# A change to a kernel

A Trainium2 kernel in raw Bass. Each change is traced through the code before it is run; then its result is given, and at the end why.

## The inputs

From the reference program:

~~~python
kernel_name = 'mk_adaln_d1_jaxref_r2_6effe8'
~~~

The reference program's inputs, by name, type and shape:

~~~text
L0_attn_x: float32 [4, 2048, 512]
L0_attn_W_qkv: float32 [512, 1536]
L0_attn_b_qkv: float32 [1536]
L0_attn_W_proj: float32 [512, 512]
L0_attn_b_proj: float32 [512]
L0_ffn_attn_mask: bool [2048, 2048]
L0_ffn_Wg: float32 [512, 16]
L0_ffn_Wq: float32 [16, 512, 64]
L0_ffn_bq: float32 [16, 64]
L0_ffn_Wkv: float32 [16, 512, 128]
L0_ffn_bkv: float32 [16, 128]
L0_ffn_Wo: float32 [16, 64, 512]
L0_ffn_bo: float32 [512]
L0_ffn_ln_g: float32 [512]
L0_ffn_ln_b: float32 [512]
L0_c: float32 [4, 512]
L0_wmod: float32 [512, 3072]
~~~

## The kernel

This version passes the check below. Parts that the changes do not touch are left out, as marked.

~~~python
from contextlib import ExitStack
import concourse.bass as bass
from concourse import mybir
ALU = mybir.AluOpType
ACT = mybir.ActivationFunctionType
AX = mybir.AxisListType
F32 = mybir.dt.float32
F16 = mybir.dt.float16
BF16 = mybir.dt.bfloat16
P = 128
EPS = 1e-5
W_SCALE = 64.0
M_SCALE = 256.0
MASKED = -1e30
def wait_value(count):
    return max(count, 0) if isinstance(count, int) else count
def adaln_block_kernel(nc, x, w_qkv, b_qkv, w_proj, b_proj, ln_g, ln_b, c, w_mod, b_cols, rope, out):
    B, T, C = x.shape
    N_QKV = w_qkv.shape[1]
    HS = 32
    H = C // HS
    HG = P // HS
    NG = H // HG
    KC = C // P
    NT = T // P
    QC = 512
    TPC = QC // P
    NC_ = T // QC
    GW = HG * 3 * HS
    R = 3 * HS
    RM = R + 2
    SCALE = float(HS) ** -0.5
    STEPS = [(cq, kt) for cq in range(NC_) for kt in range(TPC * (cq + 1))]
    UNITS = [(qt, kc) for qt in range(NT) for kc in range(qt // TPC + 1)]
    NS = len(STEPS)
    assert len(UNITS) == NS
    PAIRS = [s for s, (cq, kt) in enumerate(STEPS) if kt < TPC * cq and kt % 2 == 0]
    NP = len(PAIRS)
    LEAVE = {cq: max(i for i, (q, _) in enumerate(STEPS) if q == cq) + 1 for cq in range(NC_ - 1)}
    LEAVE[NC_ - 1] = -1
    FAST = {"leave": 0, 0: 1, 1: 1, 2: 2, 3: 2, "norm": 2, "high": 3, "low": 4, "store": 5}
    LATE = {0: 2, 1: 2, 2: 3, 3: 3, "norm": 3, "high": 4, "low": 4, "store": 5}
    SLOW = {"leave": 0, 0: 1, 1: 2, 2: 3, 3: 4, "norm": 4, "high": 5, "low": 6, "store": 7}
    def leaving(s, stage, own):
        for cq, at in LEAVE.items():
            steps = LATE if cq == NC_ - 1 else FAST if own else SLOW
            if stage in steps and at + steps[stage] == s:
                return cq
        return None
    T0 = (NT - NT // 3 - 1) // 2
    HEAD_AT = {6 + 2 * k: k for k in range(NT)}
    OWN_AT = {start + 2 * k: TPC * cq + k for cq, start in enumerate((12, 20, 31)) for k in range(TPC)}
    def tail_at(g, first, last):
        if first:
            return {}
        if g < 2:
            return {s: g * T0 + k for k, s in enumerate((2, 8, 16, 24, 30))}
        if g == (2 if last else 3):
            return {s: 2 * T0 + k for k, s in enumerate((2, 8, 14, 20, 26, 30))}
        return {}
    def head_at(g, last):
        return HEAD_AT if g == 2 and not last else {}
    def own_at(g, last):
        return OWN_AT if g == NG - 1 and last else {}
    def product_load(s, tail, head):
        def width(s):
            cq, kt = STEPS[s]
            return (TPC - max(kt - TPC * cq, 0)) / TPC
        load = 4 * width(s)
        if s > 0:
            load += 4.2 * width(s - 1)
            if STEPS[s - 1][1] >= TPC * STEPS[s - 1][0]:
                load += 4.2 * width(s - 1)
        return load + 4.2 * (s - 3 in PAIRS) + 6 * (s in tail) + 2 * (s in head)
    def vector_load(s, tail, head):
        load = 2.4 * sum(leaving(s, part, False) is not None for part in range(TPC))
        load += sum(c * (s - at in tail) for at, c in ((0, 1.7), (2, 2.2), (4, 4), (6, 2.2), (8, 4)))
        return load + 2.7 * (s in head) + 2.2 * (s + 2 in head) + (s + 1 in head)
    def unit_plan(tail, head):
        fits = lambda r: [min(5, max(0, r * product_load(s, tail, head) - vector_load(s, tail, head))) for s in range(NS)]
        r = 0.0
        while sum(fits(r)) < NS * HG:
            r += 0.01
        plan, k, done = [], 0, 0.0
        for room in fits(r):
            done += room
            upto = min(NS * HG, k + 5, int(done + 0.5))
            plan.append([(i // HG, i % HG) for i in range(k, upto)])
            k = upto
        assert k == NS * HG
        return plan
    RING = NG * NS * HG + 2 * NT
    ot_d = nc.dram_tensor("attn_out_T", (B, P, NG, 2, T), F16, kind="Internal").ap()
    mod_d = nc.dram_tensor("modulation", (B, 8, C), F32, kind="Internal").ap()
    w16_d = nc.dram_tensor("w_qkv_halves", (P, 2, KC, N_QKV), F16, kind="Internal").ap()
    with ExitStack() as ctx:
        def sb(name, shape, dt):
            return ctx.enter_context(nc.sbuf_tensor(name, shape, dt))
        def sem(name):
            return ctx.enter_context(nc.semaphore(name))
        hT = sb("hT", [P, 2, KC, T], F16)
        wg = sb("wg", [P, 2, KC, GW], F16)
        wp16 = sb("wp16", [P, 2, KC, C], F16)
        qk = sb("qk", [P, 2, 2, HG, T], F16)
        v32 = sb("v32", [P, 2, NT, HG * HS], F32)
        prob = sb("prob", [P, 3, 2, 2, QC], F32)
        psum2 = sb("psum2", [P, 2, 2, QC], F32)
        bc = sb("bc", [P, 6, C], F32)
        bv = sb("bv", [P, HG * HS], F32)
        bqk = sb("bqk", [P, NG * 2], F32)
        turn = sb("turn", [P, 2, 2, QC], F32)
        xs = sb("xs", [P, 2, C], F32)
        wk = sb("wk", [P, 2, C], F32)
        x1 = sb("x1", [P, 2, C], F32)
        otin = sb("otin", [P, 2, NG, 2, 2 * P], F16)
        xr = sb("xr", [P, 2, QC], F32)
        xw = sb("xw", [P, 2, QC], F32)
        half = sb("half", [P, 2, 2, QC], F16)
        osum = sb("osum", [P, QC], F32)
        dsum = sb("dsum", [P, QC], F32)
        ot16 = sb("ot16", [P, 2, QC], F16)
        mpart = sb("mpart", [P, HG, NT, NC_], F32)
        nmax = sb("nmax", [P, HG * NT], F32)
        nm16 = sb("nm16", [P, 2, HG * NT], F16)
        mrow = sb("mrow", [P, P], F16)
        ident = sb("ident", [P, P], F32)
        ident16 = sb("ident16", [P, P], F16)
        identb = sb("identb", [P, P], BF16)
        mask_qk = sb("mask_qk", [P, P], BF16)
        mask_kq = sb("mask_kq", [P, P], BF16)
        ones = sb("ones", [P, HS], F32)
        cT = sb("cT", [P, KC, B], F32)
        eT = sb("eT", [P, KC, B], F32)
# ... lines 134 to 149 left out
        rows = qk[:].rearrange("p a b h t -> p (a b h t)").bitcast(F32)[0:B, KC * 6 * C:(KC * 6 + 8) * C].rearrange(
            "p (m n) -> p m n", n=C)
# ... lines 152 to 154 left out
        def tail_buffers(b, t):
            if isinstance(b, int) and b == B - 1 and t >= NT - TPC:
                i = t - (NT - TPC)
                return end_x[:, i, :], end_wk[:, i, :], end_x1[:, i, :]
            return xs[:, t % 2, :], wk[:, t % 2, :], x1[:, t % 2, :]
        NBK = 3
        ps_scores = [ctx.enter_context(nc.psum_tensor(f"ps_scores{i}", [P, QC], F32)) for i in range(NBK)]
        ps_out = ctx.enter_context(nc.psum_tensor("ps_out", [P, QC], F32))
        ps_den = ctx.enter_context(nc.psum_tensor("ps_den", [P, QC], F32))
        ring = [ctx.enter_context(nc.psum_tensor(f"ring{i}", [P, QC], F32)) for i in range(NBK)]
# ... lines 165 to 173 left out
        head_stat, head_rstd, head_norm, head_scaled, head_hi, head_done = (
            sem(n) for n in ("head_stat", "head_rstd", "head_norm", "head_scaled", "head_hi", "head_done"))
        qk_mm, v_mm, x_evac, v_evac, sin_done, turned, hi_done, lo_done = (
            sem(n) for n in ("qk_mm", "v_mm", "x_evac", "v_evac", "sin_done", "turned", "hi_done", "lo_done"))
        turn_ld = [sem(f"turn_ld{i}") for i in range(2)]
        stack_dma = [sem(f"stack_dma{i}") for i in range(2)]
        ring_full, ring_free = sem("ring_full"), sem("ring_free")
        max_split, max_turned, max_rows, max_dma = (
            sem(n) for n in ("max_split", "max_turned", "max_rows", "max_dma"))
        scores_done, exp_done, prob_used, pair_sum, pair_used = (
            sem(n) for n in ("scores_done", "exp_done", "prob_used", "pair_sum", "pair_used"))
        sums_left, recip_done, out_normed, out_hi, out_split, end_split = (
            sem(n) for n in ("sums_left", "recip_done", "out_normed", "out_hi", "out_split", "end_split"))
        tail_x_bias, tail_x1_sum, tail_stats1, tail_rstd1, tail_x1_shift, tail_stats2, tail_rstd2, tail_done = (
            sem(n) for n in ("tail_x_bias", "tail_x1_sum", "tail_stats1", "tail_rstd1", "tail_x1_shift",
                             "tail_stats2", "tail_rstd2", "tail_done"))
        def job_base(b):
            return NT // 2 if isinstance(b, int) and b == 0 else NT * b
        def ring_base(b):
            return NS * HG if isinstance(b, int) and b == 0 else NS * HG + RING * b - NT
        def ring_first(b):
            return ring_base(b if isinstance(b, int) and b == 0 else 1) % NBK
        assert RING % NBK == 0
        assert NC_ == 4 and NBK == 3
        def job(G, c, kind):
            return 2 * (NC_ * G + c) + kind
        def batches(body):
            for b in range(B - 1):
                body(b, first=b == 0, last=False)
            return body(B - 1, first=False, last=True)
        block = ctx.enter_context(nc.Block())
        @block.sync
        def _(sp):
            def load_x(b, t, to=None):
                if not isinstance(b, int):
                    sp.wait_ge(mod_st, 32)
                sp.dma_start(xs[:, t % 2, :] if to is None else to, x[b, t * P:(t + 1) * P, :]).then_inc(x_ld[t % 2], 16)
            def load_columns(b):
                with nc.allow_non_contiguous_dma(reason="a batch's columns of the modulation, 1024 words"):
                    for i in range(2):
                        sp.dma_start(colmod[:, i, :], mod_d[b, i, :].rearrange("(k p) -> p k", p=P)).then_inc(col_ld, 16)
            def load_group(g):
                sp.dma_start(wg[:].rearrange("p a k n -> p (a k) n"), w16_d[:, :, :, g * GW:(g + 1) * GW].rearrange(
                    "p a k n -> p (a k) n")).then_inc(wg_ld, 16)
                sp.dma_start(bv[:], b_qkv[g * GW + 2 * P:(g + 1) * GW].rearrange("(a n) -> a n", a=1).to_broadcast(
                    [P, P])).then_inc(wg_ld, 16)
# ... lines 220 to 227 left out
            for i, row in enumerate((b_proj, ln_g, ln_b)):
                sp.dma_start(prow[:, i, :], row.rearrange("(a n) -> a n", a=1).to_broadcast([B, C])).then_inc(row_ld, 16)
            sp.dma_start(bqk[:], b_cols).then_inc(rope_ld, 16)
            sp.wait_ge(wqkv_split, 1)
            sp.dma_start(w16_d, stage_w16).then_inc(w_st, 16)
            sp.wait_ge(mod_row, 1)
            sp.dma_start(mod_d[:, 0:2, :], rows[:, 0:2, :]).then_inc(mod_st, 16)
            sp.wait_ge(mod_st, 16)
            load_columns(0)
            for t in range(2, NT):
                sp.wait_ge(head_norm, t - 1)
                load_x(0, t)
                if t == 3:
                    sp.wait_ge(w_st, 16)
                    load_group(0)
                    sp.wait_ge(mod_row, 2)
                    sp.dma_start(mod_d[:, 2:8, :], rows[:, 2:8, :]).then_inc(mod_st, 16)
            sp.wait_ge(mod_st, 32)
            def load_turn(S):
                if S >= 2:
                    sp.wait_ge(turned, 2 * (S - 1))
                c = S % NC_
                sp.dma_start(turn[:, S % 2], rope[:, :, c * QC:(c + 1) * QC]).then_inc(turn_ld[S % 2], 16)
            def stack_halves(G, c, kind):
                j = job(G, c, kind)
                sp.wait_ge(lo_done, j + 1)
                for r, a in enumerate((0, 0, 1) if kind == 0 else (0, 1, 0)):
                    sp.dma_start(qk[r * HS:(r + 1) * HS, G % 2, kind, :, c * QC:(c + 1) * QC],
                                 half[:, kind, a, :]).then_inc(stack_dma[kind], 16)
            def qkv(G, before):
                for c in range(NC_):
                    if c > 0:
                        stack_halves(G, c - 1, 1)
                    if G < NG * B - 1 or c < NC_ - 1:
                        load_turn(NC_ * G + c + 1)
                    if c == 0 and before is not None:
                        maxima_rows(before, before % 2)
                    stack_halves(G, c, 0)
                stack_halves(G, NC_ - 1, 1)
            def maxima_rows(G, par):
                sp.wait_ge(max_rows, G + 1)
                for i in range(2):
                    sp.dma_start(qk[R + i:R + i + 1, par, 0, :, :].rearrange("p h (t q) -> p (h t) q", q=P),
                                 mrow[i * HG * NT:(i + 1) * HG * NT, :]).then_inc(max_dma, 16)
            def tail_loads(b, t, xs_use, count):
                Z = NT * b + t
                if t == 0:
                    sp.wait_ge(tail_done, wait_value(Z))
                    sp.wait_ge(mod_st, 32)
                    sp.dma_start(bc[:], mod_d[b, 2:8, :].rearrange("(a m) n -> a m n", a=1).to_broadcast(
                        [P, 6, C])).then_inc(bc_ld, 16)
                if t % TPC == 0:
# ... lines 280 to 288 left out
            def store_out(b, t):
                sp.wait_ge(tail_done, NT * b + t + 1)
                sp.wait_ge(mod_st, 32)
                sp.dma_start(out[b, t * P:(t + 1) * P, :], tail_buffers(b, t)[2]).then_inc(out_dma[t % 2], 16)
            def end_attention(t):
                sp.wait_ge(tail_stats1, NT * (B - 1) + t - 2)
                sp.dma_start(otin[:, t // 2 % 2, 0:NG - 1], ot_d[B - 1, :, 0:NG - 1, :, t * P:(t + 2) * P]).then_inc(
                    ot_ld[t // 2 % 2], 16)
            def body(b, first, last):
                for g in range(NG):
                    if last and g == NG - 1:
                        maxima_rows(NG * b + g, g % 2)
                    else:
                        qkv(NG * b + g + 1, NG * b + g)
                    if not (last and g >= NG - 2):
                        sp.wait_ge(v_evac, NC_ * (NG * b + g + 2))
                        load_group((g + 2) % NG)
                    tail, head, own = tail_at(g, first, last), head_at(g, last), own_at(g, last)
                    for s in range(NS):
                        cq = leaving(s, "store", bool(own))
                        if cq == NC_ - 1 and g == 0 and not first:
                            store_ot(b - 1, NG - 1, cq)
                        elif cq is not None and not (cq == NC_ - 1 and g == 0):
                            store_ot(b, g - (cq == NC_ - 1), cq)
                        if s + 2 in tail:
                            t = tail[s + 2]
                            Z = NT * (b - 1) + t
                            if t < 2 or (t < 2 * T0 + 2 and t >= 2 * T0 and not last):
                                tail_loads(b - 1, t, head_norm, NT * (b + 1 + (t > 1)))
                            else:
                                tail_loads(b - 1, t, tail_done, Z - 1)
                        if s - 9 in tail:
# ... lines 321 to 325 left out
                        if own and s == NS - 2:
# ... lines 327 to 330 left out
                            end_attention(NT - TPC)
                        if s == 0 and head:
                            load_columns(b + 1)
                        if s + 5 in head:
                            t = head[s + 5]
                            if t >= 2 or first:
                                sp.wait_ge(head_norm, NT * (b + 1) + t - 1)
                            elif t == 0:
                                sp.wait_ge(tail_done, NT * (b - 1) + 2 * T0)
                            load_x(b + 1, t)
            def store_ot(b, g, cq):
                sp.wait_ge(out_split, NC_ * (NG * b + g) + cq + 1)
                sp.wait_ge(mod_st, 32)
                sp.dma_start(ot_d[b, :, g, :, cq * QC:(cq + 1) * QC], ot16[:]).then_inc(ot_dma, 16)
            load_turn(0)
            qkv(0, None)
            load_group(1)
            batches(body)
# ... lines 349 to 354 left out
        def _(pool):
# ... lines 356 to 372 left out
            def inv_std(dst, src):
                pool.tensor_tensor(vare[:, 0, :], src[:, 1:2], eps_t[:], ALU.add)
                pool.drain()
                return pool.tensor_tensor(dst, vare[:, 0, :], neg_half[:], ALU.pow)
            def head_tile(b, t):
                pool.wait_ge(head_stat, NT * b + t + 1)
                inv_std(rstd[:, t % 2, :], mv[:, t % 2, :]).then_inc(head_rstd, 1)
            def sines(G, c, kind):
                j = job(G, c, kind)
                S = NC_ * G + c
                pool.wait_ge(turn_ld[S % 2], 16 * (S // 2 + 1))
                pool.wait_ge(x_evac, j + 1)
                pool.tensor_tensor(xw[:, j % 2, :], xw[:, j % 2, :], turn[:, S % 2, 1, :], ALU.mult).then_inc(sin_done, 1)
            def head_low(b, t):
                pool.wait_ge(head_hi, NT * b + t + 1)
                pool.tensor_tensor(hT[:, 1, :, t * P:(t + 1) * P], x1[:, t % 2, :].rearrange("p (k q) -> p k q", k=KC),
                                   hT[:, 0, :, t * P:(t + 1) * P], ALU.subtract).then_inc(head_done, 1)
            def add_pair(G, j):
                s = PAIRS[j]
                for p in range(2):
                    pool.wait_ge(exp_done, HG * (NS * G + s + 1) + 2 * p + 2)
                    pool.wait_ge(pair_used, wait_value(NP * G + j))
                    pool.tensor_tensor(psum2[:, p], prob[:, s % 3, p], prob[:, (s + 1) % 3, p],
                                       ALU.add).then_inc(pair_sum, 1)
            def out_norm(G, cq):
                pool.wait_ge(recip_done, TPC * (NC_ * G + cq + 1))
                pool.tensor_tensor(osum[:], osum[:], dsum[:], ALU.mult).then_inc(out_normed, 1)
            def out_low(G, cq):
                pool.wait_ge(out_hi, NC_ * G + cq + 1)
                pool.tensor_tensor(ot16[:, 1, :], osum[:], ot16[:, 0, :],
                                   ALU.subtract).then_inc(out_split, 1)
            def tail_x(b, t, job):
                if t == 0:
                    pool.wait_ge(bc_ld, 16 * (b + 1))
                x_, _, _ = tail_buffers(b, t)
                pool.wait_ge(x_ld[t % 2], 16 * (job + 1))
                pool.tensor_tensor(x_, x_, bc[:, 1, :], ALU.add).then_inc(tail_x_bias, 1)
            def tail_stage(b, t, stage, use, job):
                Z = NT * b + t
                i = t % 2
                if stage == 0:
                    tail_x(b, t, job)
                    pool.drain()
                    pool.wait_ge(ring_free, use + 1)
                    pool.wait_ge(out_dma[i], 16 * (NT // 2 * b + t // 2))
                    pool.tensor_tensor(x1[:, i, :], wk[:, i, :], xs[:, i, :], ALU.add).then_inc(tail_x1_sum, 1)
                elif stage == 1:
                    tail_inverse1(b, t)
                elif stage == 3:
                    tail_inverse2(b, t)
                pool.drain()
            def tail_inverse1(b, t):
                pool.wait_ge(tail_stats1, NT * b + t + 1)
                inv_std(rstd[:, t % 2, :], mv[:, t % 2, :]).then_inc(tail_rstd1, 1)
                x_, _, x1_ = tail_buffers(b, t)
                pool.tensor_tensor(x_, x1_, bc[:, 5, :], ALU.add).then_inc(tail_x1_shift, 1)
            def tail_inverse2(b, t):
                pool.drain()
                pool.wait_ge(tail_stats2, NT * b + t + 1)
                inv_std(rstd2[:, t % 2, :], mv2[:, t % 2, :]).then_inc(tail_rstd2, 1)
# ... lines 433 to 445 left out
            def body(b, first, last):
# ... lines 447 to 449 left out
                for g in range(NG):
                    G = NG * b + g
                    nxt = not (last and g == NG - 1)
                    if nxt:
                        for c in range(NC_):
                            for kind in range(2):
                                sines(G + 1, c, kind)
                    pool.drain()
                    tail, head, own = tail_at(g, first, last), head_at(g, last), own_at(g, last)
                    plan = unit_plan(tail, head)
                    uses = {}
                    for s in range(NS):
                        if nxt:
                            n += len(plan[s])
                        if s in tail:
                            uses[tail[s]] = ring_base(b) + n
                        n += (s in tail) + (s in head) + (s in own)
                        if s - 1 in PAIRS and nxt:
                            add_pair(G, PAIRS.index(s - 1))
# ... lines 469 to 499 left out
        def _(act):
# ... lines 501 to 518 left out
            def leave_qk(G, g, c, kind):
                j = job(G, c, kind)
                act.wait_ge(qk_mm, j + 1)
                act.wait_ge(lo_done, wait_value(j - 1))
                bias = bqk[:, 2 * g + kind:2 * g + kind + 1]
                for lo in (0, P // 2):
                    hi = P // 2 - lo
                    act.activation(xw[lo:lo + P // 2, j % 2, :], ps_scores[kind][hi:hi + P // 2, :], ACT.Identity,
                                   bias=bias[hi:hi + P // 2, :], scale=1.0 / W_SCALE)
                act.activation(xr[:, j % 2, :], ps_scores[kind][:, :], ACT.Identity, bias=bias,
                               scale=1.0 / W_SCALE).then_inc(x_evac, 1)
            def high(G, c, kind):
                j = job(G, c, kind)
                act.wait_ge(turned, j + 1)
                act.wait_ge(stack_dma[kind], 48 * (NC_ * G + c))
                act.copy(half[:, kind, 0, :], xr[:, j % 2, :]).then_inc(hi_done, 1)
            def qkv(G, g, before):
                for c in range(NC_):
                    leave_qk(G, g, c, 0)
                    if c > 0:
                        high(G, c - 1, 1)
                    leave_qk(G, g, c, 1)
                    if c == 0 and before is not None:
                        maxima(before)
                    high(G, c, 0)
                high(G, NC_ - 1, 1)
            def maxima(G):
                act.wait_ge(max_turned, G + 1)
                act.wait_ge(max_dma, 32 * G)
                act.copy(mrow[:], ring[0][:, 0:P // 2].bitcast(F16)).then_inc(max_rows, 1)
            act.wait_ge(rope_ld, 16)
            qkv(0, 0, None)
            def body(b, first, last):
                for g in range(NG):
                    G = NG * b + g
# ... lines 554 to 558 left out
                    for s, (cq, kt) in enumerate(STEPS):
                        w = QC - P * max(kt - TPC * cq, 0)
                        S = NS * G + s
                        for h in range(HG):
                            p = h // 2
                            act.wait_ge(scores_done, HG * S + h + 1)
                            act.wait_ge(prob_used, wait_value(S - 2 if s >= 3 else NS * G))
                            if s < 3:
                                act.wait_ge(pair_sum, wait_value(2 * NP * G))
# ... lines 568 to 582 left out
            def head_high(b, t):
                act.wait_ge(head_scaled, NT * (b - 1) + t + 1)
                act.copy(hT[:, 0, :, t * P:(t + 1) * P],
                         x1[:, t % 2, :].rearrange("p (k q) -> p k q", k=KC)).then_inc(head_hi, 1)
            def leave(G, cq):
                last_step = NS * G + max(i for i, (q, _) in enumerate(STEPS) if q == cq)
                act.wait_ge(prob_used, last_step + 1)
                act.wait_ge(out_split, wait_value(NC_ * G + cq))
                act.copy(dsum[:], ps_den[:])
                act.copy(osum[:], ps_out[:]).then_inc(sums_left, 1)
            def out_high(G, cq):
                act.wait_ge(out_normed, NC_ * G + cq + 1)
                act.wait_ge(ot_dma, wait_value(16 * (NC_ * G + cq)))
                act.copy(ot16[:, 0, :], osum[:]).then_inc(out_hi, 1)
            batches(body)
        @block.vector
        def _(dve):
            def head_stats(b, t, job):
                dve.wait_ge(x_ld[t % 2], 16 * (job + 1))
                dve.wait_ge(head_rstd, wait_value(NT * b + t - 1))
                dve.bn_stats(stats[:, t % 2, :], xs[:, t % 2, :])
                dve.drain()
                dve.bn_aggr(mv[:, t % 2, :], stats[:, t % 2, :]).then_inc(head_stat, 1)
            def head_normed(b, t):
                dve.wait_ge(head_rstd, NT * b + t + 1)
                dve.tensor_scalar(wk[:, t % 2, :], xs[:, t % 2, :], mv[:, t % 2, 0:1], rstd[:, t % 2, :],
                                  ALU.subtract, ALU.mult).then_inc(head_norm, 1)
# ... lines 610 to 672 left out
            def cosines(G, c, kind):
                j = job(G, c, kind)
                S = NC_ * G + c
                dve.wait_ge(turn_ld[S % 2], 16 * (S // 2 + 1))
                dve.wait_ge(x_evac, j + 1)
                dve.tensor_tensor(xr[:, j % 2, :], xr[:, j % 2, :], turn[:, S % 2, 0, :], ALU.mult)
            def turned_sum(G, c, kind):
                j = job(G, c, kind)
                dve.drain()
                dve.wait_ge(sin_done, j + 1)
                dve.tensor_tensor(xr[:, j % 2, :], xr[:, j % 2, :], xw[:, j % 2, :], ALU.add).then_inc(turned, 1)
            def low(G, c, kind):
                j = job(G, c, kind)
                dve.wait_ge(hi_done, j + 1)
                dve.tensor_tensor(half[:, kind, 1, :], xr[:, j % 2, :], half[:, kind, 0, :], ALU.subtract).then_inc(lo_done, 1)
            def leave_v(G, c):
                dve.wait_ge(v_mm, NC_ * G + c + 1)
                bias = bv[:].rearrange("p (o n) -> p o n", o=1).to_broadcast([P, TPC, P])
                dve.scalar_tensor_tensor(v32[:, G % 2, TPC * c:TPC * (c + 1), :],
                                         ps_scores[2][:].rearrange("p (t n) -> p t n", t=TPC), 1.0 / W_SCALE, bias,
                                         ALU.mult, ALU.add).then_inc(v_evac, 1)
            def qkv(G):
                for c in range(NC_):
                    cosines(G, c, 0)
                    turned_sum(G, c, 0)
                    cosines(G, c, 1)
                    low(G, c, 0)
                    turned_sum(G, c, 1)
                    leave_v(G, c)
                    low(G, c, 1)
            def unit_max(h, u, use, n):
                qt, kc = UNITS[u]
                w = min(QC, P * (qt + 1) - QC * kc)
                dve.wait_ge(ring_full, use + 1)
                dve.tensor_reduce(mpart[:, h, qt, kc:kc + 1], ring[n % NBK][:, 0:w], AX.X, ALU.max).then_inc(ring_free, 1)
            def maxima(G):
                dve.drain()
                dve.wait_ge(max_turned, wait_value(G))
                dve.tensor_reduce(nmax[:], mpart[:].rearrange("p h t k -> p (h t) k"), AX.X, ALU.max, negate=True)
                dve.drain()
                dve.tensor_scalar(nm16[:, 0, :], nmax[:], 1.0 / M_SCALE, None, ALU.mult)
                dve.drain()
                dve.scalar_tensor_tensor(nm16[:, 1, :], nmax[:], 1.0 / M_SCALE, nm16[:, 0, :], ALU.mult,
                                         ALU.subtract).then_inc(max_split, 1)
            def out_reciprocal(G, cq, part):
                dve.wait_ge(sums_left, NC_ * G + cq + 1)
                cols = slice(part * P, (part + 1) * P)
                dve.reciprocal(dsum[:, cols], dsum[:, cols]).then_inc(recip_done, 1)
            def out_parts(G, g, s, parts, first, own):
                for part in parts:
                    cq = leaving(s, part, own)
                    if cq is not None and not (cq == NC_ - 1 and g == 0 and first):
                        out_reciprocal(G - (cq == NC_ - 1), cq, part)
            def tail_product(b, t, use, n):
                dve.wait_ge(ring_full, use + 1)
                if t >= 2:
                    dve.wait_ge(tail_done, NT * b + t - 1)
                dve.tensor_tensor(wk[:, t % 2, :], ring[n % NBK][:, :], bc[:, 0, :], ALU.mult).then_inc(ring_free, 1)
            def tail_stage(b, t, stage):
                Z = NT * b + t
                i = t % 2
                if stage == 1:
                    dve.wait_ge(tail_x1_sum, Z + 1)
                    dve.bn_stats(stats[:, i, :], x1[:, i, :])
                    dve.drain()
                    dve.bn_aggr(mv[:, i, :], stats[:, i, :]).then_inc(tail_stats1, 1)
                elif stage == 2:
                    dve.wait_ge(tail_rstd1, Z + 1)
                    dve.scalar_tensor_tensor(wk[:, i, :], x1[:, i, :], mv[:, i, 0:1], bc[:, 2, :], ALU.subtract, ALU.mult)
                    dve.drain()
                    dve.scalar_tensor_tensor(wk[:, i, :], wk[:, i, :], rstd[:, i, :], bc[:, 3, :], ALU.mult, ALU.add)
                    dve.drain()
                elif stage == 3:
                    dve.bn_stats(stats[:, i, :], wk[:, i, :])
                    dve.drain()
                    dve.bn_aggr(mv2[:, i, :], stats[:, i, :]).then_inc(tail_stats2, 1)
                else:
                    tail_third(b, t)
            def tail_first(b, t, use, n):
                x_, wk_, x1_ = tail_buffers(b, t)
                Z = NT * b + t
# ... lines 754 to 765 left out
            def tail_second(b, t):
                _, wk_, x1_ = tail_buffers(b, t)
                i = t % 2
                dve.wait_ge(tail_rstd1, NT * b + t + 1)
                dve.scalar_tensor_tensor(wk_, x1_, mv[:, i, 0:1], bc[:, 2, :], ALU.subtract, ALU.mult)
                dve.drain()
                dve.scalar_tensor_tensor(wk_, wk_, rstd[:, i, :], bc[:, 3, :], ALU.mult, ALU.add)
                dve.drain()
                dve.bn_stats(stats[:, i, :], wk_)
                dve.drain()
                dve.bn_aggr(mv2[:, i, :], stats[:, i, :]).then_inc(tail_stats2, 1)
            def tail_third(b, t):
                x_, wk_, x1_ = tail_buffers(b, t)
                i = t % 2
                dve.wait_ge(tail_rstd2, NT * b + t + 1)
                dve.wait_ge(tail_x1_shift, NT * b + t + 1)
                dve.scalar_tensor_tensor(wk_, wk_, mv2[:, i, 0:1], bc[:, 4, :], ALU.subtract, ALU.mult)
                dve.drain()
                dve.scalar_tensor_tensor(x1_, wk_, rstd2[:, i, :], x_, ALU.mult, ALU.add).then_inc(tail_done, 1)
            for t in range(2, NT):
                head_stats(0, t, t // 2)
                dve.wait_ge(turn_done, t - 1)
                head_normed(0, t)
            qkv(0)
            for u in range(NS):
                for h in range(HG):
                    unit_max(h, u, HG * u + h, HG * u + h)
            maxima(0)
            def body(b, first, last):
                jobs = job_base(b)
                base = ring_base(b)
                n = 0
                bank0 = ring_first(b)
                for g in range(NG):
                    G = NG * b + g
                    nxt = not (last and g == NG - 1)
                    if nxt:
                        qkv(G + 1)
                    tail, head, own = tail_at(g, first, last), head_at(g, last), own_at(g, last)
                    plan = unit_plan(tail, head)
                    for s in range(NS):
                        units = plan[s] if nxt else []
                        for u, h in units[:2]:
                            unit_max(h, u, base + n, bank0 + n)
                            n += 1
                        for stage in range(1, 5):
                            if s - 2 * stage in tail:
                                tail_stage(b - 1, tail[s - 2 * stage], stage)
                        if s + 1 in head:
                            head_normed(b + 1, head[s + 1])
                        out_parts(G, g, s, (0, 2), first, bool(own))
                        for u, h in units[2:3]:
                            unit_max(h, u, base + n, bank0 + n)
                            n += 1
                        if s + 2 in head:
                            first_job = jobs if first else jobs + T0
                            head_stats(b + 1, head[s + 2], first_job + head[s + 2] // 2)
                        out_parts(G, g, s, (1, 3), first, bool(own))
                        for u, h in units[3:]:
                            unit_max(h, u, base + n, bank0 + n)
                            n += 1
                        if s in tail:
                            tail_product(b - 1, tail[s], base + n, bank0 + n)
                            n += 1
# ... lines 830 to 842 left out
            n = batches(body)
            dve.wait_ge(sums_left, NC_ * NG * B)
            dve.wait_ge(ot_dma, 16 * (NC_ * NG * B - 1))
            for part in range(TPC):
# ... lines 847 to 852 left out
                dve.drain()
                dve.tensor_tensor(ot16[:, 1, cols], osum[:, cols], ot16[:, 0, cols], ALU.subtract).then_inc(end_split, 1)
            for t in range(NT - TPC, NT + 2):
                if t < NT:
# ... lines 857 to 863 left out
        def _(pe):
# ... lines 865 to 872 left out
            def head_turn(b, t, use, n):
                pe.wait_ge(head_norm, NT * b + t + 1)
                pe.wait_ge(ring_free, wait_value(use - NBK + 1))
                for k in range(KC):
                    mm = pe.transpose(ring[n % NBK][:, k * P:(k + 1) * P], wk[:, t % 2, k * P:(k + 1) * P], ident[:])
                mm.then_inc(ring_full, 1)
            def turn_maxima(G):
                pe.wait_ge(max_split, G + 1)
                pe.transpose(ring[0][:, 0:P // 2].bitcast(F16), nm16[:].rearrange("p a n -> p (a n)"),
                             ident16[:]).then_inc(max_turned, 1)
            def qkv(G, before):
                pe.wait_ge(wg_ld, 32 * (G + 1))
                for c in range(NC_):
                    for kind in range(2):
                        qk_job(G, c, kind)
                    if c == 0 and before is not None:
                        turn_maxima(before)
                    v_job(G, c)
            def qk_job(G, c, kind):
                if c > 0:
                    pe.wait_ge(x_evac, job(G, c - 1, kind) + 1)
                i = 0
                for a, w in ((0, 0), (0, 1), (1, 0)):
                    for k in range(KC):
                        mm = pe.matmul(ps_scores[kind][:, :], wg[:, w, k, kind * P:(kind + 1) * P],
                                       hT[:, a, k, c * QC:(c + 1) * QC], start=(i == 0), stop=(i == 3 * KC - 1))
                        i += 1
                mm.then_inc(qk_mm, 1)
            def v_job(G, c):
                if c > 0:
                    pe.wait_ge(v_evac, NC_ * G + c)
                for t in range(TPC * c, TPC * (c + 1)):
                    i = 0
                    for a, w in ((0, 0), (0, 1), (1, 0)):
                        for k in range(KC):
                            mm = pe.matmul(ps_scores[2][:, (t % TPC) * P:(t % TPC + 1) * P], hT[:, a, k, t * P:(t + 1) * P],
                                           wg[:, w, k, 2 * P:3 * P], start=(i == 0), stop=(i == 3 * KC - 1))
                            i += 1
                mm.then_inc(v_mm, 1)
# ... lines 912 to 943 left out
            def scores(G, par, s, h):
                cq, kt = STEPS[s]
                q0 = P * max(kt - TPC * cq, 0)
                w = QC - q0
                diag = kt >= TPC * cq
                k = HG * s + h
                pe.wait_ge(exp_done, wait_value(HG * NS * G + (k - NBK + 1 if k >= NBK else 0)))
                mm = pe.matmul(ps_scores[k % NBK][:, 0:w], qk[0:RM, par, 1, h, kt * P:(kt + 1) * P],
                               qk[0:RM, par, 0, h, cq * QC + q0:(cq + 1) * QC], start=True, stop=not diag)
                if diag:
                    mm = pe.matmul(ps_scores[k % NBK][:, 0:P], identb[:], mask_kq[:], start=False, stop=True)
                mm.then_inc(scores_done, 1)
            def values(G, par, s, paired):
                cq, kt = STEPS[s]
                q0 = P * max(kt - TPC * cq, 0)
                if kt == 0:
                    pe.wait_ge(sums_left, wait_value(NC_ * G + cq))
                pe.wait_ge(exp_done, HG * (NS * G + s + 1))
                for h in range(HG):
                    mm = pe.matmul(ps_out[h * HS:(h + 1) * HS, q0:QC], v32[:, par, kt, h * HS:(h + 1) * HS],
                                   prob[:, s % 3, h // 2, h % 2, 0:QC - q0], start=kt == 0,
                                   stop=kt == TPC * (cq + 1) - 1)
                if kt < TPC * cq and paired:
                    mm.then_inc(prob_used, 1)
# ... lines 968 to 996 left out
            def body(b, first, last):
# ... lines 998 to 1000 left out
                for g in range(NG):
                    G = NG * b + g
# ... lines 1003 to 1044 left out
_INS = ["L0_attn_x", "L0_attn_W_qkv", "L0_attn_b_qkv", "L0_attn_W_proj", "L0_attn_b_proj", "L0_ffn_ln_g",
        "L0_ffn_ln_b", "L0_c", "L0_wmod"]
def rope_tables(T, HS, HG):
    import numpy as np
    pos = np.arange(T, dtype=np.float32)[:, None]
    i = np.arange(1, HS // 2 + 1, dtype=np.float32)[None]
    theta = np.float32(1.0) / np.float32(10000.0) ** (np.float32(2.0) * (i - np.float32(1.0)) / np.float32(HS))
    ang = (pos * theta).T
    cos, sin = (np.repeat(f(ang), HG, axis=0) for f in (np.cos, np.sin))
    return np.stack([np.concatenate([cos, cos]), np.concatenate([-sin, sin])], axis=1).astype(np.float32)
def by_kind(a, NG, HG, HS):
    import numpy as np
    lead = a.shape[:-1]
    heads = a.reshape(lead + (NG, HG, 3, HS)).swapaxes(-3, -2)
    turned = heads[..., 0:2, :, :].reshape(lead + (NG, 2, HG, HS // 2, 2))
    turned = np.moveaxis(turned, (-3, -2, -1), (-1, -2, -3)).reshape(lead + (NG, 2, HG * HS))
    plain = heads[..., 2:3, :, :].reshape(lead + (NG, 1, HG * HS))
    return np.concatenate([turned, plain], axis=-2).reshape(a.shape)
def kernel(**inputs):
# ... lines 1064 to 1075 left out
    for name, value in named:
        a = _np.ascontiguousarray(value)
        arrays[f"in_{name}_dram"] = a
        args.append(nc.dram_tensor(f"in_{name}_dram", a.shape, _mybir.dt.from_np(a.dtype), kind="ExternalInput").ap())
    out = nc.dram_tensor("out_0_dram", inputs["L0_attn_x"].shape, _mybir.dt.float32, kind="ExternalOutput").ap()
# ... lines 1081 to 1084 left out
~~~

## The check

Each version is built for the chip and then run in the instruction-level simulator with its race detector on. The run must end, and the outputs must be finite and agree with the reference within bounds. A version can fail by a data race, a semaphore race, a deadlock, NaN or inf, wrong values, a read of memory that it has not written, or a refusal by the build. The simulator fills memory that was never written with NaN and refuses most reads of bytes that still belong to an earlier tile. The race detector takes semaphore waits and drains, with what follows from them, as order. Queue order serves between TensorE's matmuls and transposes, except in the row-tile case below; on another engine it does not order a compute instruction's write after an earlier compute instruction's read, whatever the distance. It also counts as data races, when nothing orders them, two engines on one PSUM bank and 32-partition quadrant, reads included; two matmuls from different row tiles of one tiling mode into one bank and quadrant; and two Pool instructions in which different Q7 cores both read or both write the same 16 partitions, the cores being counted from each operand's start partition. A wait on an engine's compute instruction covers its earlier compute instructions. Most reads of SBUF or PSUM bytes last written under another tensor's name are refused, padding included.

## Change 1, to the kernel above

~~~diff
--- before.py
+++ after.py
@@ -38,9 +38,9 @@
     NP = len(PAIRS)
     LEAVE = {cq: max(i for i, (q, _) in enumerate(STEPS) if q == cq) + 1 for cq in range(NC_ - 1)}
     LEAVE[NC_ - 1] = -1
-    FAST = {"leave": 0, 0: 1, 1: 1, 2: 2, 3: 2, "norm": 2, "high": 3, "low": 4, "store": 5}
-    LATE = {0: 2, 1: 2, 2: 3, 3: 3, "norm": 3, "high": 4, "low": 4, "store": 5}
-    SLOW = {"leave": 0, 0: 1, 1: 2, 2: 3, 3: 4, "norm": 4, "high": 5, "low": 6, "store": 7}
+    FAST = {"leave": 0, "spread": 0, "recip": 1, "rows": 1, "norm": 2, "high": 3, "low": 4, "store": 5}
+    LATE = {"high": 2, "low": 3, "store": 4}
+    SLOW = {"leave": 0, "spread": 0, "recip": 2, "rows": 3, "norm": 5, "high": 6, "low": 7, "store": 8}
     def leaving(s, stage, own):
         for cq, at in LEAVE.items():
             steps = LATE if cq == NC_ - 1 else FAST if own else SLOW
@@ -73,7 +73,7 @@
                 load += 4.2 * width(s - 1)
         return load + 4.2 * (s - 3 in PAIRS) + 6 * (s in tail) + 2 * (s in head)
     def vector_load(s, tail, head):
-        load = 2.4 * sum(leaving(s, part, False) is not None for part in range(TPC))
+        load = 0.5 * (leaving(s, "recip", False) is not None)
         load += sum(c * (s - at in tail) for at, c in ((0, 1.7), (2, 2.2), (4, 4), (6, 2.2), (8, 4)))
         return load + 2.7 * (s in head) + 2.2 * (s + 2 in head) + (s + 1 in head)
     def unit_plan(tail, head):
@@ -92,6 +92,7 @@
     RING = NG * NS * HG + 2 * NT
     ot_d = nc.dram_tensor("attn_out_T", (B, P, NG, 2, T), F16, kind="Internal").ap()
     mod_d = nc.dram_tensor("modulation", (B, 8, C), F32, kind="Internal").ap()
+    rows_d = nc.dram_tensor("sum_inverses", (HG, QC), F32, kind="Internal").ap()
     w16_d = nc.dram_tensor("w_qkv_halves", (P, 2, KC, N_QKV), F16, kind="Internal").ap()
     with ExitStack() as ctx:
         def sb(name, shape, dt):
@@ -118,6 +119,7 @@
         half = sb("half", [P, 2, 2, QC], F16)
         osum = sb("osum", [P, QC], F32)
         dsum = sb("dsum", [P, QC], F32)
+        dense = sb("dense", [P, QC // HS], F32)
         ot16 = sb("ot16", [P, 2, QC], F16)
         mpart = sb("mpart", [P, HG, NT, NC_], F32)
         nmax = sb("nmax", [P, HG * NT], F32)
@@ -182,6 +184,7 @@
             sem(n) for n in ("max_split", "max_turned", "max_rows", "max_dma"))
         scores_done, exp_done, prob_used, pair_sum, pair_used = (
             sem(n) for n in ("scores_done", "exp_done", "prob_used", "pair_sum", "pair_used"))
+        dense_ld, rows_st, rows_ld = (sem(n) for n in ("dense_ld", "rows_st", "rows_ld"))
         sums_left, recip_done, out_normed, out_hi, out_split, end_split = (
             sem(n) for n in ("sums_left", "recip_done", "out_normed", "out_hi", "out_split", "end_split"))
         tail_x_bias, tail_x1_sum, tail_stats1, tail_rstd1, tail_x1_shift, tail_stats2, tail_rstd2, tail_done = (
@@ -258,11 +261,16 @@
                 for c in range(NC_):
                     if c > 0:
                         stack_halves(G, c - 1, 1)
+                    if c == 1 and before is not None:
+                        load_inverses(before, NC_ - 1)
                     if G < NG * B - 1 or c < NC_ - 1:
                         load_turn(NC_ * G + c + 1)
                     if c == 0 and before is not None:
+                        spread_sums(before, NC_ - 1)
                         maxima_rows(before, before % 2)
                     stack_halves(G, c, 0)
+                    if c == 0 and before is not None:
+                        store_inverses(before, NC_ - 1)
                 stack_halves(G, NC_ - 1, 1)
             def maxima_rows(G, par):
                 sp.wait_ge(max_rows, G + 1)
@@ -305,6 +313,13 @@
                         load_group((g + 2) % NG)
                     tail, head, own = tail_at(g, first, last), head_at(g, last), own_at(g, last)
                     for s in range(NS):
+                        cq = leaving(s, "spread", bool(own))
+                        if cq is not None:
+                            spread_sums(NG * b + g, cq)
+                        cq = leaving(s, "rows", bool(own))
+                        if cq is not None:
+                            store_inverses(NG * b + g, cq)
+                            load_inverses(NG * b + g, cq)
                         cq = leaving(s, "store", bool(own))
                         if cq == NC_ - 1 and g == 0 and not first:
                             store_ot(b - 1, NG - 1, cq)
@@ -338,6 +353,19 @@
                             elif t == 0:
                                 sp.wait_ge(tail_done, NT * (b - 1) + 2 * T0)
                             load_x(b + 1, t)
+            def spread_sums(G, cq):
+                sp.wait_ge(sums_left, NC_ * G + cq + 1)
+                with nc.allow_non_contiguous_dma(reason="one of 32 equal rows a head, 64 B a partition"):
+                    for h in range(HG):
+                        sp.dma_start(dense[h * HS:(h + 1) * HS, :],
+                                     dsum[h * HS:h * HS + 1, :].rearrange("o (j i) -> o j i", j=HS)).then_inc(dense_ld, 16)
+            def store_inverses(G, cq):
+                sp.wait_ge(recip_done, NC_ * G + cq + 1)
+                sp.dma_start(rows_d.rearrange("h (j i) -> (h j) i", j=HS), dense[:]).then_inc(rows_st, 16)
+            def load_inverses(G, cq):
+                sp.wait_ge(rows_st, 16 * (NC_ * G + cq + 1))
+                sp.dma_start(dsum[:], rows_d.rearrange("h (o q) -> h o q", o=1).to_broadcast([HG, HS, QC])).then_inc(
+                    rows_ld, 16)
             def store_ot(b, g, cq):
                 sp.wait_ge(out_split, NC_ * (NG * b + g) + cq + 1)
                 sp.wait_ge(mod_st, 32)
@@ -395,7 +423,7 @@
                     pool.tensor_tensor(psum2[:, p], prob[:, s % 3, p], prob[:, (s + 1) % 3, p],
                                        ALU.add).then_inc(pair_sum, 1)
             def out_norm(G, cq):
-                pool.wait_ge(recip_done, TPC * (NC_ * G + cq + 1))
+                pool.wait_ge(rows_ld, 16 * (NC_ * G + cq + 1))
                 pool.tensor_tensor(osum[:], osum[:], dsum[:], ALU.mult).then_inc(out_normed, 1)
             def out_low(G, cq):
                 pool.wait_ge(out_hi, NC_ * G + cq + 1)
@@ -454,6 +482,8 @@
                         for c in range(NC_):
                             for kind in range(2):
                                 sines(G + 1, c, kind)
+                            if c == 2:
+                                out_norm(G, NC_ - 1)
                     pool.drain()
                     tail, head, own = tail_at(g, first, last), head_at(g, last), own_at(g, last)
                     plan = unit_plan(tail, head)
@@ -691,9 +721,11 @@
                 dve.scalar_tensor_tensor(v32[:, G % 2, TPC * c:TPC * (c + 1), :],
                                          ps_scores[2][:].rearrange("p (t n) -> p t n", t=TPC), 1.0 / W_SCALE, bias,
                                          ALU.mult, ALU.add).then_inc(v_evac, 1)
-            def qkv(G):
+            def qkv(G, before):
                 for c in range(NC_):
                     cosines(G, c, 0)
+                    if c == 0 and before is not None:
+                        out_reciprocal(before, NC_ - 1)
                     turned_sum(G, c, 0)
                     cosines(G, c, 1)
                     low(G, c, 0)
@@ -714,15 +746,9 @@
                 dve.drain()
                 dve.scalar_tensor_tensor(nm16[:, 1, :], nmax[:], 1.0 / M_SCALE, nm16[:, 0, :], ALU.mult,
                                          ALU.subtract).then_inc(max_split, 1)
-            def out_reciprocal(G, cq, part):
-                dve.wait_ge(sums_left, NC_ * G + cq + 1)
-                cols = slice(part * P, (part + 1) * P)
-                dve.reciprocal(dsum[:, cols], dsum[:, cols]).then_inc(recip_done, 1)
-            def out_parts(G, g, s, parts, first, own):
-                for part in parts:
-                    cq = leaving(s, part, own)
-                    if cq is not None and not (cq == NC_ - 1 and g == 0 and first):
-                        out_reciprocal(G - (cq == NC_ - 1), cq, part)
+            def out_reciprocal(G, cq):
+                dve.wait_ge(dense_ld, 16 * HG * (NC_ * G + cq + 1))
+                dve.reciprocal(dense[:], dense[:]).then_inc(recip_done, 1)
             def tail_product(b, t, use, n):
                 dve.wait_ge(ring_full, use + 1)
                 if t >= 2:
@@ -786,7 +812,7 @@
                 head_stats(0, t, t // 2)
                 dve.wait_ge(turn_done, t - 1)
                 head_normed(0, t)
-            qkv(0)
+            qkv(0, None)
             for u in range(NS):
                 for h in range(HG):
                     unit_max(h, u, HG * u + h, HG * u + h)
@@ -800,7 +826,7 @@
                     G = NG * b + g
                     nxt = not (last and g == NG - 1)
                     if nxt:
-                        qkv(G + 1)
+                        qkv(G + 1, G)
                     tail, head, own = tail_at(g, first, last), head_at(g, last), own_at(g, last)
                     plan = unit_plan(tail, head)
                     for s in range(NS):
@@ -813,14 +839,15 @@
                                 tail_stage(b - 1, tail[s - 2 * stage], stage)
                         if s + 1 in head:
                             head_normed(b + 1, head[s + 1])
-                        out_parts(G, g, s, (0, 2), first, bool(own))
+                        cq = leaving(s, "recip", bool(own))
+                        if cq is not None:
+                            out_reciprocal(G, cq)
                         for u, h in units[2:3]:
                             unit_max(h, u, base + n, bank0 + n)
                             n += 1
                         if s + 2 in head:
                             first_job = jobs if first else jobs + T0
                             head_stats(b + 1, head[s + 2], first_job + head[s + 2] // 2)
-                        out_parts(G, g, s, (1, 3), first, bool(own))
                         for u, h in units[3:]:
                             unit_max(h, u, base + n, bank0 + n)
                             n += 1
~~~

### Trace

1. The hunks, in order.
 - FAST, LATE and SLOW: the per-part keys 0 to 3 go; "spread", "recip" and "rows" come; LATE keeps only "high", "low", "store".
 - `vector_load`: the term for reciprocals shrinks, so `unit_plan` places units differently.
 - `rows_d`: a new DRAM tensor (HG, QC) F32. `dense`: a new SBUF tensor [P, 16] F32, 64 B a partition.
 - Semaphores `dense_ld`, `rows_st`, `rows_ld` are added.
 - SP `qkv`: `spread_sums`, `store_inverses`, `load_inverses` are called with `(before, NC_ - 1)`.
 - SP `body`: the same three are called with `NG * b + g` at "spread" and "rows".
 - SP: the three functions are defined; they touch `dsum`, `dense`, `rows_d`.
 - Pool `out_norm` waits on `rows_ld` in place of `recip_done`; Pool `body` calls `out_norm(G, NC_ - 1)` after the sines of c == 2.
 - DVE `qkv(G, before)` calls `out_reciprocal(before, NC_ - 1)` at c == 0; `out_reciprocal` now works on `dense`; `out_parts` is removed; callers follow.

2. The constants. `assert NC_ == 4`, QC = 512, so T = 2048, NT = 16, TPC = 4. STEPS has 4 + 8 + 12 + 16 = 40 entries. LEAVE = {0: 4, 1: 12, 2: 24, 3: -1}. HG = 4. With SLOW, cq 0 has spread at s = 4, recip at 6, rows at 7, norm at 9, high at 10, low at 11, store at 12. `leaving` for cq 3 uses LATE, which has no "spread", "recip", "rows" or "norm", so the loops over s handle those only for cq 0 to 2. "high" for cq 3 falls at s = 1, "low" at 2, "store" at 3.

3. Are the new operands legal? `dsum[h * HS:h * HS + 1, :].rearrange("o (j i) -> o j i", j=HS)` is one partition viewed as 32 by 16, and the destination is `dense[h * HS:(h + 1) * HS, :]`, 32 partitions by 16. Both hold 512 elements, and neither side steps partitions outside dim 0. `rows_d.rearrange("h (j i) -> (h j) i", j=HS)` is 128 by 16, matching `dense[:]`. The broadcast source [4, 32, 512] holds as many elements as `dsum[:]` [128, 512]; repetition sits on the source only. Whether the builder balances those two shapes is not shown. No fault is visible here.

4. Is one round over `dense`, `rows_d` and `dsum` ordered? ACT `leave` writes `dsum`, then `act.copy(osum[:], ps_out[:]).then_inc(sums_left, 1)`, which covers the earlier copy. SP waits `sums_left`, issues four loads of 16 each, and DVE waits `16 * HG * (NC_ * G + cq + 1)`, the full count. The store waits `recip_done`, the load waits `rows_st`, and Pool waits `rows_ld`. Each DMA that reads what another wrote is preceded by a wait for the full count, which is what the Trainium skill's page "DMA: Bandwidth & Descriptors" asks for. Reuse is covered by `act.wait_ge(out_split, wait_value(NC_ * G + cq))` in `leave`, because the next `dsum` write comes after the previous round's `out_low`. Within a round the order is sound.

5. Which group do the calls in `qkv` name? SP `body` runs `qkv(NG * b + g + 1, NG * b + g)` first in iteration g, so `before` = G, the group of this same iteration. The replaced DVE code called `out_reciprocal(G - (cq == NC_ - 1), cq, part)`: the fourth chunk handled in iteration G was that of group G - 1. The unchanged `store_ot(b, g - (cq == NC_ - 1), cq)` also takes the previous group's. The new calls take group G itself. Is group G's attention already over when its iteration starts?

6. First trip on SP, b = 0, g = 0. The call is `qkv(1, 0)`. At c = 0, `load_turn(5)` waits `turned` >= 8, which the eight jobs of group 0 supply. Then `spread_sums(0, 3)` executes `sp.wait_ge(sums_left, NC_ * G + cq + 1)`, that is `sums_left` >= 4. Behind it on the SP queue stand `maxima_rows(0, 0)`, `stack_halves(1, 0, 0)` and the whole loop over s of iteration 0. That loop holds `spread_sums`, `store_inverses` and `load_inverses` for (0, 0), (0, 1), (0, 2).

7. Can `sums_left` reach 4 while SP stands there? Only `leave` increments it, by 1 a call. `leave(0, 0)` waits `out_split` >= 0 for its buffers, but `leave(0, 1)` waits `out_split` >= 1. `out_split` comes from `out_low`, which waits `out_hi` >= 1; `out_hi` from `out_high`, which waits `out_normed` >= 1; `out_normed` from `out_norm`, whose least wait is `pool.wait_ge(rows_ld, 16)`. `rows_ld` is raised only by `load_inverses`, and every such DMA stands behind the blocked wait on SP. So `sums_left` can be at most 1, and SP needs 4. The cycle closes whatever order the left-out lines of ACT give.

8. Does it get even that far? `leave(0, 0)` waits `prob_used` >= 4, which needs scores of group 0. Those read `qk[0:RM, par, 0, ...]`, whose rows R and R + 1 are written by `maxima_rows(0, 0)`, also behind the blocked wait. PE's wait for them is in left-out lines, so this second cycle is not needed for the finding.

9. DVE on the same trip. `qkv(1, 0)` issues `cosines(1, 0, 0)`, then `out_reciprocal(0, 3)` waits `dense_ld` >= 16 * 4 * 4 = 256. The value is 0, since no `spread_sums` has been issued. `turned_sum(1, 0, 0)` stands behind it, so `turned` stays at 8, and ACT's `high(1, 0, 0)`, which waits `turned` >= 9, would stop as well.

10. Pool on the same trip. `sines(1, 0, 0)` and `sines(1, 0, 1)` wait on `turn_ld` and `x_evac`. Even past c = 2, `out_norm(0, 3)` waits `rows_ld` >= 64 before any round has run, ahead of the norms of cq 0 to 2. This is the same mistake in time on a third engine.

11. Could a middle or last trip differ? In iteration G, `spread_sums(G, 3)` wants `sums_left` >= 4G + 4 while chunks 4G to 4G + 3 belong to the attention that follows it on SP. For the last group of the last batch `qkv` is not called, so that round is skipped and DVE's end code takes over, partly left out. Neither rescues the first trip.

12. Weighing. Step 7 is a cycle that no schedule avoids, met at the first iteration: SP waits for four departures of group 0, and the second departure waits on a DMA queued behind SP's wait. Before it only the first projection and the maxima of group 0 have run, with no new access in them. The operand question of step 3 shows no refusal, and no race in the new buffers precedes the stop. The forecast is that the run does not end: a deadlock.

Verdict before the run: it deadlocks (chance of passing: 2 in 100).

### Result

The version deadlocked.

~~~text
DeadlockException: Deadlock detected!
simulate(): machine quiescent with 42 timeline(s) still parked — deadlock:
  core 0 I-151: parked on SemWait { wait: SyncWait { sync_type: semaphore, id: 160, ant_name: Some("sums_left"), wait_mode: sem_ge_imm, wait_value: Some(4), wait_reg: None }, receive_overhead_ns: 0 }
  core 0 I-17106: parked on SemWait { wait: SyncWait { sync_type: semaphore, id: 157, ant_name: Some("dense_ld"), wait_mode: sem_ge_imm, wait_value: Some(256), wait_reg: None }, receive_overhead_ns: 7 }
  core 0 I-2301: parked on SemWait { wait: SyncWait { sync_type: semaphore, id: 136, ant_name: Some("x_evac"), wait_mode: sem_ge_imm, wait_value: Some(11), wait_reg: None }, receive_overhead_ns: 35 }
  core 0 I-26157: parked on SemWait { wait: SyncWait { sync_type: semaphore, id: 137, ant_name: Some("v_evac"), wait_mode: sem_ge_imm, wait_value: Some(5), wait_reg: None }, receive_overhead_ns: 29 }
[cut]
~~~

## Trying a fix

Steps 5 to 7 and 9 found it: SP parked on `sums_left` 4, DVE on `dense_ld` 256. The message is cut. The calls must name group G - 1, skip the first trip, and also run in the last iteration, which calls no `qkv` for a following group.

~~~diff
--- before.py
+++ after.py
@@ -262,14 +262,15 @@
                     if c > 0:
                         stack_halves(G, c - 1, 1)
-                    if c == 1 and before is not None:
-                        load_inverses(before, NC_ - 1)
+                    if c == 1 and before:
+                        load_inverses(before - 1, NC_ - 1)
                     if G < NG * B - 1 or c < NC_ - 1:
                         load_turn(NC_ * G + c + 1)
                     if c == 0 and before is not None:
-                        spread_sums(before, NC_ - 1)
+                        if before > 0:
+                            spread_sums(before - 1, NC_ - 1)
                         maxima_rows(before, before % 2)
                     stack_halves(G, c, 0)
-                    if c == 0 and before is not None:
-                        store_inverses(before, NC_ - 1)
+                    if c == 0 and before:
+                        store_inverses(before - 1, NC_ - 1)
                 stack_halves(G, NC_ - 1, 1)
             def maxima_rows(G, par):
@@ -306,5 +307,8 @@
                 for g in range(NG):
                     if last and g == NG - 1:
+                        spread_sums(NG * b + g - 1, NC_ - 1)
                         maxima_rows(NG * b + g, g % 2)
+                        store_inverses(NG * b + g - 1, NC_ - 1)
+                        load_inverses(NG * b + g - 1, NC_ - 1)
                     else:
                         qkv(NG * b + g + 1, NG * b + g)
@@ -483,6 +487,8 @@
                             for kind in range(2):
                                 sines(G + 1, c, kind)
-                            if c == 2:
-                                out_norm(G, NC_ - 1)
+                            if c == 2 and G > 0:
+                                out_norm(G - 1, NC_ - 1)
+                    else:
+                        out_norm(G - 1, NC_ - 1)
                     pool.drain()
                     tail, head, own = tail_at(g, first, last), head_at(g, last), own_at(g, last)
@@ -725,6 +731,6 @@
                 for c in range(NC_):
                     cosines(G, c, 0)
-                    if c == 0 and before is not None:
-                        out_reciprocal(before, NC_ - 1)
+                    if c == 0 and before:
+                        out_reciprocal(before - 1, NC_ - 1)
                     turned_sum(G, c, 0)
                     cosines(G, c, 1)
@@ -830,4 +836,6 @@
                     tail, head, own = tail_at(g, first, last), head_at(g, last), own_at(g, last)
                     plan = unit_plan(tail, head)
+                    if not nxt:
+                        out_reciprocal(G - 1, NC_ - 1)
                     for s in range(NS):
                         units = plan[s] if nxt else []
~~~

SP, DVE and Pool now serve chunk 3 of group G - 1 in iteration G, before its first high part, and the counts run without a gap up to the last group, which the end code serves. The main risk is the place of `leave` for chunk 3 on ACT, in left-out lines: it has to come before the next projection, likely after the loop over s. A race in the buffers, never yet reached by a run, is the lesser risk. Chance of passing: 77 in 100.

The patched version passed the check.

The run confirms the new group and places, not each hunk alone; no chip ran the patched version. The patch cures the fault. In the last iteration, which has no projection, SP, DVE and Pool serve the round ahead of their loops over s. The forecast guessed the place of ACT's `leave` for chunk 3, which is in left-out lines; the pass shows only that it comes early enough for SP's wait, not on which line it stands. "up to the last group, which the end code serves" is too wide: its chunks 0 to 2 use the loops.

## Why change 1 failed

The deciding rule comes from the code: each engine's stream is in order, and a wait holds everything behind it. A wait must not need an increment whose only source is queued behind that wait.

Before the change the offset in `out_reciprocal(G - (cq == NC_ - 1), cq, part)` kept the fourth chunk one group behind, and the guard on `first` skipped the first trip.

A chip would hang too (not run): the Trainium skill's page "Debugging Trainium Hangs" names unsatisfiable semaphore waits as a cause.

The trace in hindsight. The forecast of a deadlock was right. Steps 6 and 7 decided it, and step 9's number is the printed one.

Step 12 is false in "only the first projection and the maxima of group 0 have run". The parked `v_evac` 5 is likely PE's `v_job(1, 1)`; before it stand both `qk_job(1, 1, kind)`, whose waits need `x_evac` 9 and 10, so group 1's projection was already under way.

Step 10's Pool stop was not reached: `x_evac` 11 is likely `sines(1, 1, 0)`, before `out_norm(0, 3)`. The patched version names group G - 1 there. Step 8's PE wait lies in left-out lines. Step 3's doubt about the builder is settled: the program was built and simulated.

To carry over. When a software-pipelined stage moves to another place in an engine's stream, recompute which group's data exists there, and check whether the increments that each of its waits needs depend on work queued behind that same wait.
